# A change to a kernel

A Trainium2 kernel in raw Bass. Each change is traced through the code before it is run; then its result is given, and at the end why.

## The inputs

From the reference program:

~~~python
kernel_name = 'mk_flamingo_gated_d4_seqx_r4_87e1f9'
~~~

The reference program's inputs, by name, type and shape:

~~~text
x: float32 [2, 1024, 256]
ctx_1024: float32 [2, 77, 256]
mask_1x1xSxS2_ik0: int32 [1, 1, 1024, 77]
g_xattn: float32 [4]
g_ffn: float32 [4]
L0_xattn_Wq: float32 [256, 256]
L0_xattn_bq: float32 [256]
L0_xattn_Wk: float32 [256, 256]
L0_xattn_bk: float32 [256]
L0_xattn_Wv: float32 [256, 256]
L0_xattn_bv: float32 [256]
L0_xattn_Wo: float32 [256, 256]
L0_xattn_bo: float32 [256]
L0_ffn_gate_w: float32 [16, 256]
L0_ffn_Wg: float32 [16, 512, 256]
L0_ffn_Wu: float32 [16, 512, 256]
L0_ffn_Wd: float32 [16, 256, 512]
L0_ffn_Ws_g: float32 [512, 256]
L0_ffn_Ws_u: float32 [512, 256]
L0_ffn_Ws_d: float32 [256, 512]
L1_xattn_Wq: float32 [64, 256]
L1_xattn_bq: float32 [64]
L1_xattn_Wk: float32 [64, 256]
L1_xattn_bk: float32 [64]
L1_xattn_Wv: float32 [256, 256]
L1_xattn_bv: float32 [256]
L1_ffn_w1: float32 [1024, 256]
L1_ffn_conv_w: float32 [1024, 1, 3]
L1_ffn_conv_b: float32 [1024]
L1_ffn_w2: float32 [256, 1024]
L2_xattn_W: float32 [256, 256]
L2_xattn_b: float32 [256]
L2_ffn_w_up: float32 [1024, 256]
L2_ffn_w_down: float32 [256, 1024]
L3_xattn_w_q: float32 [256, 256]
L3_xattn_w_k: float32 [256, 256]
L3_xattn_w_v: float32 [256, 256]
L3_xattn_w_o: float32 [256, 256]
L3_ffn_wg: float32 [8, 256]
L3_ffn_w1: float32 [8, 512, 256]
L3_ffn_w3: float32 [8, 512, 256]
L3_ffn_w2: float32 [8, 256, 512]
~~~

## The kernel

This version passes the check below. Parts that the changes do not touch are left out, as marked.

~~~python
from contextlib import ExitStack
import numpy as np
import concourse.bass as bass
from concourse import mybir
F32 = mybir.dt.float32
F32R = mybir.dt.float32r
BF16 = mybir.dt.bfloat16
I32 = mybir.dt.int32
U32 = mybir.dt.uint32
ALU = mybir.AluOpType
ACT = mybir.ActivationFunctionType
AX = mybir.AxisListType
P = 128
B, S, D = 2, 1024, 256
NT = B * S // P
TB = S // P
# ... lines 17 to 22 stand in the diff
_made = []
class Steps:
    def __init__(self, sem, base=0):
        self.sem, self.base, self.n = sem, base, 0
    def did(self, ins):
        self.n += 1
        return ins.then_inc(self.sem, 1)
    def last(self):
        return self.base + self.n
class Core:
    pass
def sbuf(nc, ctx, name, shape, dt=F32):
    _used[name] = _used.get(name, 0) + 1
    name = f"{name}_{_used[name]}"
    return ctx.enter_context(nc.sbuf_tensor(name, shape, dt))
def semaphores(nc, ctx, prefix, names):
    made = [ctx.enter_context(nc.semaphore(prefix + n)) for n in names.split()]
    _made.extend(made)
    return made
def lasting_semaphores(nc, ctx, prefix, names):
    return [ctx.enter_context(nc.semaphore(prefix + n)) for n in names.split()]
# ... lines 44 to 50 left out
def load_and_constants(nc, ctx, K, ins):
    K.ps = ctx.enter_context(nc.psum_tensor("ps", [P, 8, 512], F32))
    K.x = sbuf(nc, ctx, "x_sb", [P, NT, D])
    K.xn = sbuf(nc, ctx, "xn_sb", [P, NT, D])
    K.ident = sbuf(nc, ctx, "ident", [P, P])
# ... lines 56 to 68 stand in the diff
    K.x_in = semaphores(nc, ctx, "x_in", "0 1")
    s_const, s_ctx, s_tr, s_dve = semaphores(nc, ctx, "load_", "const ctx tr dve")
    with nc.Block() as block:
        @block.sync
        def _(sp):
            sp.dma_start(K.ctx_nat[:, :, :], ins["ctx_1024"].rearrange("b k d -> k b d")).then_inc(s_ctx, 16)
            sp.dma_start(K.gate[:, :, :], ins["gates"].partition_broadcast(P)).then_inc(s_ctx, 16)
            for b in range(B):
                sp.dma_start(K.x[:, b * TB:(b + 1) * TB, :],
                             ins["x"][b].rearrange("(t p) d -> p t d", p=P)).then_inc(K.x_in[b], 16)
# ... lines 79 to 85 stand in the diff
            pool.memset(K.hpow[:, :], 0.5).then_inc(s_const, 1)
            pool.memset(K.zeros[:, :], 0.0).then_inc(s_const, 1)
# ... lines 88 to 100 stand in the diff
            pe.wait_ge(s_ctx, 32)
            for b in range(B):
                for k in range(KT):
                    m = pe.transpose(K.ps[:, 0, (k * B + b) * L:(k * B + b + 1) * L],
                                     K.ctx_nat[:, b, k * P:(k + 1) * P], K.ident[0:L, 0:L])
            m.then_inc(s_tr, 1)
        @block.scalar
        def _(act):
            act.wait_ge(s_ctx, 32)
            act.activation(K.gate[:, :, :], K.gate[:, :, :], ACT.Tanh).then_inc(s_dve, 1)
        @block.vector
        def _(dve):
            dve.wait_ge(s_const, 8)
# ... lines 114 to 119 stand in the diff
    def add(self, name, shape, src):
        t = sbuf(self.nc, self.ctx, "w_" + name, shape)
        self.loads.append((t[tuple([slice(None)] * len(shape))], src))
        return t
    def rows(self, name):
        src = self.ins[name].rearrange("(k p) o -> p k o", p=P)
        return self.add(name, list(src.shape), src)
    def experts(self, name):
        src = self.ins[name].rearrange("e (k p) o -> p e k o", p=P)
        t = sbuf(self.nc, self.ctx, "w_" + name, list(src.shape))
# ... lines 130 to 132 left out
    def same(self, name):
        return self.add(name, list(self.ins[name].shape), self.ins[name])
    def repeated(self, name, n=P):
        return self.add(name, [n, self.ins[name].shape[0]], self.ins[name].partition_broadcast(n))
class Norm:
    def __init__(self, nc, ctx, K, tag, loads, ternary=False, to_dram=None, prefetch=(), banks=range(8),
                 loaded=None):
        self.K, self.loads, self.ternary, self.to_dram, self.prefetch = K, loads, ternary, to_dram, prefetch
        self.banks = banks
        self.have_stats, K.have_stats = K.have_stats, True
        self.s_stat, self.s_vec, self.s_pow, self.rows, self.s_tr, self.turned, self.s_out, self.loaded = semaphores(
            nc, ctx, tag, "stat vec pow rows tr turned out weights")
        self.all_loaded = 16 * len(loads)
        if loaded is not None:
            self.loaded, self.all_loaded = loaded
    def bank(self, u):
        return self.banks[u % len(self.banks)]
    def vector(self, dve):
        K, nv, st, s_vec = self.K, self.K.nv, self.K.st, self.s_vec
# ... lines 152 to 183 left out
        with dve.Fori(0, NT) as t:
            dve.tensor_scalar(K.xn[:, t, :], K.x[:, t, :], nv[:, 3, bass.ds(t, 1)], scale[:, bass.ds(t, 1)],
                              ALU.subtract, ALU.mult).then_inc(self.rows, 1)
# ... lines 187 to 193 left out
    def sync(self, sp):
        for dst, src in self.loads:
            sp.dma_start(dst, src).then_inc(self.loaded, 16)
        for dst, src, sem in self.prefetch:
            sp.dma_start(dst, src).then_inc(sem, 16)
        if self.to_dram is not None:
            for q in range(4):
                sp.wait_ge(self.rows, 4 * (q + 1))
# ... lines 202 to 204 left out
        if self.loads:
            sp.wait_ge(self.loaded, self.all_loaded)
    def tensor(self, pe):
        K = self.K
        for t in range(NT):
            u = t // 2
            pe.wait_ge(self.rows, t + 1)
# ... lines 212 to 216 left out
            if t % 2:
                m.then_inc(self.s_tr, 1)
    def scalar(self, act):
        K = self.K
        for u in range(NT // 2):
# ... lines 222 to 240 stand in the diff
        pT = sbuf(nc, c, tag + "pT", [P, 2, NC, P])
        mx = sbuf(nc, c, tag + "mx", [P, 2, H])
# ... lines 243 to 258 stand in the diff
                norm.sync(sp)
                if mask is not None:
                    sp.dma_start(mi[:, :, :], mask.rearrange("(t p) k -> p t k", p=P)).then_inc(s_mask, 16)
            @block.tensor
            def _(pe):
# ... lines 264 to 293 stand in the diff
                    for r in which:
                        lo, hi = rounds[r]
                        if r != 1:
                            pe.wait_ge(pt_sb, b * 3 * TB + 3 * i + (r == 2) + 1)
                        for part in range(lo, hi):
                            n = rows[part]
                            m = pe.transpose(ps[0:n, 4 + r % 2, (part - lo) * P:(part - lo + 1) * P],
                                             pr[:, i % 2, part * P:part * P + n], K.ident[:, :])
                        m.then_inc(pt_ps, 1)
                def values(b, i):
                    pe.wait_ge(o_used, b * TB + i + 1)
# ... lines 305 to 313 stand in the diff
                    pe.wait_ge(on_ready, b * TB + i + 1)
                    pe.wait_ge(x_done, b * TB + i + 1)
                    for k in range(KT):
                        m = pe.transpose(ps[:, 7, k * P:(k + 1) * P], on[:, i % 2, k * P:(k + 1) * P], K.ident[:, :])
                    m.then_inc(oT_ps, 1)
                def project(b, i):
                    pe.wait_ge(oT_sb, b * TB + i + 1)
                    for k in range(KT):
                        m = pe.matmul(ps[:, 7, D:2 * D], oT[:, k * P:(k + 1) * P], wo[:, k, :],
# ... lines 323 to 334 stand in the diff
                    pe.wait_ge(s_set, SET)
                    pe.wait_ge(s_used, b * TB + 1)
                    scores(b, 0)
                    scores(b, 1)
                    for i in range(TB):
# ... lines 340 to 351 left out
            def _(act):
                act.wait_ge(norm.loaded, norm.all_loaded)
                act.wait_ge(s_kv, 1)
                for ct in range(KT):
                    if bk is None:
                        act.activation(kT[:, ct, :], ps[:, 4, ct * 256:ct * 256 + B * L], ACT.Copy).then_inc(s_kt, 1)
# ... lines 358 to 374 stand in the diff
                        dst = qT[:, n // 2, (n % 2) * 512:(n % 2 + 1) * 512]
                        if bq is None:
                            act.activation(dst, ps[:, n, :], ACT.Copy).then_inc(q_sb, 1)
                        else:
                            act.activation(dst, ps[:, n, :], ACT.Identity,
                                           bias=bq[:, n // 2:n // 2 + 1]).then_inc(q_sb, 1)
                    exps(b, 0)
                    for i in range(TB):
                        if i + 1 < TB:
                            exps(b, i + 1)
                        for r, (lo, hi) in enumerate(rounds):
                            if i and r == 2:
                                act.wait_ge(oT_ps, b * TB + i)
                                act.activation(oT[:, :], ps[:, 7, 0:D], ACT.Copy).then_inc(oT_sb, 1)
                            act.wait_ge(pt_ps, b * 3 * TB + 3 * i + r + 1)
                            if i >= 2 and r == 0:
                                act.wait_ge(o_ready, b * TB + i - 1)
                            if r < 2:
                                act.activation(pT[:, i % 2, lo:hi, :].rearrange("p a b -> p (a b)"),
                                               ps[:, 4 + r, :], ACT.Copy).then_inc(pt_sb, 1)
                            else:
                                act.activation(pT[:, i % 2, lo, :], ps[:, 4, 0:P], ACT.Copy)
                                act.activation(pT[0:rows[-1], i % 2, lo + 1, :], ps[0:rows[-1], 4, P:2 * P],
                                               ACT.Copy).then_inc(pt_sb, 1)
                    act.wait_ge(oT_ps, b * TB + TB)
# ... lines 400 to 449 stand in the diff
                    dve.wait_ge(s_ready, b * TB + i + 1)
                    if i >= 2:
# ... lines 452 to 481 stand in the diff
                                      rden[:, i % 2, :].unsqueeze(2).broadcast_to([P, H, HD]),
                                      ALU.mult).then_inc(on_ready, 1)
                    dve.wait_ge(on_ready, b * TB + i + 1)
# ... lines 485 to 495 stand in the diff
                    for i in range(TB):
                        if i + 2 < TB:
                            front(b, i + 2)
                        normalise(b, i)
                        if i:
                            residual(b, i - 1)
                    residual(b, TB - 1)
def sigmoid_attention(nc, ctx, K, tag, norm, layer, wqn, wk, wv, bq, bk, bv):
    QK = 64
    ps = K.ps
    with ExitStack() as c:
# ... lines 507 to 511 left out
        s_kv, s_kvb, s_a, s_ab, s_ps, s_z, s_y, s_x = semaphores(nc, c, tag, "kv kvb a ab s_ps z y x")
        gate = K.gate[:, 0, layer:layer + 1]
        groups = B * S // 512
        with nc.Block() as block:
# ... lines 516 to 522 left out
            def _(pe):
                pe.wait_ge(norm.loaded, norm.all_loaded)
# ... lines 525 to 531 left out
                m.then_inc(s_kv, 1)
# ... lines 533 to 566 left out
            def _(act):
                act.wait_ge(norm.loaded, norm.all_loaded)
                act.wait_ge(s_kv, 1)
                act.activation(kp[:, :], ps[0:QK, 0, 0:B * L], ACT.Identity, bias=bk[:, 0:1]).then_inc(s_kvb, 1)
                act.activation(v[:, :, :].rearrange("p b d -> p (b d)"), ps[0:L, 1, :], ACT.Copy).then_inc(s_kvb, 1)
                act.wait_ge(s_a, 1)
                act.activation(cb[:, :], ps[0:L, 3, 0:B], ACT.Copy, scale=QK ** -0.5).then_inc(s_ab, 1)
                act.activation(a[:, :, :], ps[:, 2, :].rearrange("p (k c) -> p k c", k=KT)[:, :, 0:B * L],
                               ACT.Copy).then_inc(s_ab, 1)
# ... lines 576 to 585 left out
            def _(dve):
                norm.vector(dve)
                dve.wait_ge(norm.rows, NT)
                for n in range(2 * groups):
                    dve.wait_ge(s_y, n + 1)
                    xt = K.x[:, 2 * n:2 * n + 2, :].rearrange("p t d -> p (t d)")
                    dve.scalar_tensor_tensor(xt, ps[:, 6 + n % 2, :], gate, xt, ALU.mult, ALU.add).then_inc(s_x, 1)
# ... lines 593 to 595 left out
def align_attention(nc, ctx, K, tag, norm, layer, wT, wn, bc):
    ps = K.ps
    with ExitStack() as c:
# ... lines 599 to 601 left out
        sm = sbuf(nc, c, tag + "sm", [P, 2, 4, L])
        pr = sbuf(nc, c, tag + "pr", [P, 2, 4, L])
        pT = sbuf(nc, c, tag + "pT", [L, 2, 512])
        vec = sbuf(nc, c, tag + "vec", [P, 2, 4, 4])
        s_e, s_eb, s_a, s_ab, s_ps, s_mx, s_sh, s_p, s_sum, s_c, s_tp, s_tb, s_y, s_x = semaphores(
            nc, c, tag, "e eb a ab s_ps mx sh p sum c tp tb y x")
        gate = K.gate[:, 0, layer:layer + 1]
        groups = B * S // 512
        with nc.Block() as block:
# ... lines 611 to 617 left out
            def _(pe):
                pe.wait_ge(norm.loaded, norm.all_loaded)
# ... lines 620 to 667 left out
            def _(act):
                act.wait_ge(norm.loaded, norm.all_loaded)
                act.wait_ge(s_e, 1)
                for e in range(KT):
                    act.activation(eo[:, e, :], ps[:, 0, e * 256:e * 256 + B * L], ACT.Identity,
                                   bias=bc[:, e:e + 1]).then_inc(s_eb, 1)
                act.wait_ge(s_a, 1)
                act.activation(cr[:, :], ps[0:1, 2, 0:B * L], ACT.Copy).then_inc(s_ab, 1)
                act.activation(a[:, :, :], ps[:, 1, :].rearrange("p (k c) -> p k c", k=KT)[:, :, 0:B * L],
                               ACT.Copy).then_inc(s_ab, 1)
# ... lines 678 to 689 left out
            def _(dve):
                norm.vector(dve)
                dve.wait_ge(norm.rows, NT)
                def front(g):
                    dve.wait_ge(s_ps, g + 1)
                    sc = ps[:, g % 2, 0:4 * L].rearrange("p (i k) -> p i k", i=4)
# ... lines 696 to 732 left out
def bitnet_ffn(nc, ctx, K, tag, norm, layer, w1, w2, cw, cbias):
    F = 1024
    FT = F // P
    ps = K.ps
    psb = [ps[:, k, :].bitcast(BF16) for k in range(8)]
    with ExitStack() as c:
# ... lines 739 to 746 left out
        wv = sbuf(nc, c, tag + "wv", [P, 4, 2])
# ... lines 748 to 755 left out
        qT = sbuf(nc, c, tag + "qT", [P, 2, F], BF16)
        part = sbuf(nc, c, tag + "part", [P, 2, 32])
# ... lines 758 to 761 left out
        gate = K.gate[:, 1, layer:layer + 1]
# ... lines 763 to 766 left out
        with nc.Block() as block:
# ... lines 768 to 782 left out
            def _(pe):
# ... lines 784 to 803 left out
                with pe.Fori(0, B) as b:
# ... lines 805 to 830 left out
                    def down(i):
# ... lines 832 to 848 left out
            def _(act):
# ... lines 850 to 855 left out
                for n, w in enumerate((w1, w2)):
                    act.activation(wt[:, n, :], w[:, :, :].rearrange("p k f -> p (k f)"), ACT.Identity,
                                   bias=magic[:, 0:1], scale=wv[:, 2, n:n + 1]).then_inc(s_wm, 1)
# ... lines 859 to 865 left out
                with act.Fori(0, B) as b:
# ... lines 867 to 878 left out
                    def scaled(i):
# ... lines 880 to 882 left out
                        act.activation(qf[:, i % 2, :], turned(i), ACT.Identity,
                                       bias=magic[:, 0:1], scale=tv[:, 3, i:i + 1]).then_inc(qf_sb, 1)
# ... lines 885 to 980 left out
def ternary_ffn(nc, ctx, K, tag, norm, layer, wu, wd):
    F = 1024
    FT = F // P
    W = 512
    NH = S // W
    ps = K.ps
    with ExitStack() as c:
# ... lines 988 to 990 left out
        wv = sbuf(nc, c, tag + "wv", [P, 4, 2])
# ... lines 992 to 999 left out
        part = sbuf(nc, c, tag + "part", [P, 2, 32])
        (s_part,) = semaphores(nc, c, tag, "part")
        s_set, s_sum, x_hi, x_lo, u_ps, h_sb, h_hi, h_lo, h_sq, q_step, q_ps, vstep, rms, y_ps, x_done = semaphores(
            nc, c, tag, "set sum x_hi x_lo u_ps h_sb h_hi h_lo h_sq q_step q_ps vstep rms y_ps xd")
        gate = K.gate[:, 1, layer:layer + 1]
# ... lines 1005 to 1124 left out
def expert_choice_ffn(nc, ctx, K, tag, norm, layer, gw, sg, su, sd, wg_d, wu_d, wd_d, xn_dram, acc_dram):
    E, F = 16, 512
# ... lines 1127 to 1129 left out
    W = 2 * P
    ps = K.ps
# ... lines 1132 to 1134 left out
    with ExitStack() as c:
        lg = sbuf(nc, c, tag + "lg", [P, NT, E])
        sc = sbuf(nc, c, tag + "sc", [P, TB, B, E])
# ... lines 1138 to 1161 left out
        gate = K.gate[:, 1, layer:layer + 1]
        with nc.Block() as block:
# ... lines 1164 to 1189 left out
            def _(pool):
# ... lines 1191 to 1193 left out
                pool.affine_select(out=boff[:, :], in_=boff[:, :], compare_op=ALU.is_ge, fill=0.0, base=-E,
                                   pattern=[[0, 1]], channel_multiplier=1).then_inc(off, 1)
# ... lines 1196 to 1237 left out
            def down(pe, n, p, w):
# ... lines 1239 to 1393 left out
def top2_ffn(nc, ctx, K, tag, norm, layer, gw, w1, w3, w2, n_weights, xn_dram, acc_dram, out):
    E, F, TOP = 8, 512, 2
    FT = F // P
    ps = K.ps
# ... lines 1398 to 1400 left out
    gate = K.gate[:, 1, layer:layer + 1]
    with ExitStack() as c:
# ... lines 1403 to 1406 left out
        with ExitStack() as r:
# ... lines 1408 to 1416 left out
            lo = sbuf(nc, r, tag + "lo", [P, TOP, NT])
# ... lines 1418 to 1435 left out
            with nc.Block() as block:
# ... lines 1437 to 1479 left out
                def _(pool):
# ... lines 1481 to 1486 left out
                    pool.affine_select(out=tri[:, :], in_=K.ones[:, :], compare_op=ALU.is_ge, fill=0.0, base=-1,
                                       pattern=[[1, P]], channel_multiplier=-1).then_inc(const, 1)
                @block.vector
                def _(dve):
# ... lines 1491 to 1553 left out
                    for n in range(TOP):
                        dve.tensor_tensor(in_lane[:, n, :, :], lo[:, n, :].unsqueeze(2).broadcast_to([P, NT, P]),
                                          lane[:, :].unsqueeze(1).broadcast_to([P, NT, P]), ALU.is_equal).then_inc(lane_rdy, 1)
# ... lines 1557 to 1566 left out
        with ExitStack() as r:
# ... lines 1568 to 1574 left out
            xt_ps, xt_sb, h1_ps, up_ps, silu, h_sb, ht_ps, ht_sb, y_ps, y_sb, yo_free, all_in, stored = semaphores(
                nc, r, tag, "xt_ps xt_sb h1_ps up_ps silu h_sb ht_ps ht_sb y_ps y_sb yo_free all_in stored")
            x_in, y_out = K.rows_taken, K.rows_given
            with nc.Block() as block:
                @block.gpsimd
                def _(pool):
                    def gather(j):
                        pool.indirect_dma_start(xs[j % 2][:, :], None, xn_dram[:, :],
                                                bass.IndirectOffsetOnAxis(ap=take[:, j:j + 1], axis=0)).then_inc(x_in[j % 2], 16)
                    for p in range(2):
                        gather(p)
                    pool.sem_inc(yo_free, 2)
# ... lines 1587 to 1589 left out
                    for j in range(NTILE):
# ... lines 1591 to 1594 left out
                        if j:
                            pool.wait_ge(y_out[(j - 1) % 2], 16 * ((j - 1) // 2 + 1))
                            pool.sem_inc(yo_free, 1)
# ... lines 1598 to 1602 left out
                    pool.sem_inc(all_in, 1)
                @block.sync
                def _(sp):
                    flat = out.rearrange("b s d -> (b s) d")
                    sp.wait_ge(all_in, 1)
                    for q in range(4):
                        rows = slice(q * B * S // 4, (q + 1) * B * S // 4)
                        sp.dma_start(flat[rows, :], acc_dram[rows, :]).then_inc(stored, 16)
                    sp.wait_ge(stored, 64)
                @block.tensor
                def _(pe):
# ... lines 1614 to 1654 left out
                    for sem in (ht_ps, y_ps):
                        pe.sem_inc(sem, 2)
# ... lines 1657 to 1670 left out
                def _(dve):
# ... lines 1672 to 1674 left out
                    def pair(k, last):
# ... lines 1676 to 1688 left out
                        for p in range(2):
# ... lines 1690 to 1692 left out
                            of_tile = weight[:, j:j + 1] if last else weight[:, bass.ds(j, 1)]
                            dve.tensor_scalar(yo[p][:, :], ps[:, Y_BANK[p], 0:D], of_tile, None, ALU.mult).then_inc(y_sb, 1)
                    dve.sem_inc(h_sb, 2)
                    dve.sem_inc(ht_sb, 2)
                    dve.sem_inc(y_sb, 2)
                    dve.sem_inc(xt_sb, 1)
                    copy_turned(0)
                    with dve.Fori(0, NPAIR - 1) as k:
                        pair(k, False)
                    pair(NPAIR - 1, True)
def flamingo(nc, ins, out):
    K = Core()
    with ExitStack() as ctx:
        load_and_constants(nc, ctx, K, ins)
        K.row_gathered = lasting_semaphores(nc, ctx, "row_gathered", "0 1")
        K.row_scattered = lasting_semaphores(nc, ctx, "row_scattered", "0 1")
        K.rows_taken = lasting_semaphores(nc, ctx, "rows_taken", "0 1")
        K.rows_given = lasting_semaphores(nc, ctx, "rows_given", "0 1")
        early = Weights(nc, ctx, ins)
        wq2, wk2, wv2 = early.same("L1_xattn_Wq"), early.rows("L1_xattn_Wk"), early.rows("L1_xattn_Wv")
        bq2, bk2, bv2 = early.same("L1_xattn_bq"), early.same("L1_xattn_bk"), early.repeated("L1_xattn_bv", 1)
        wT4, wn4, bc4 = early.rows("L2_xattn_W"), early.rows("L2_xattn_Wn"), early.same("L2_xattn_b")
        w6 = [early.rows("L3_xattn_w_" + n) for n in "qkvo"]
        (early_in,) = lasting_semaphores(nc, ctx, "early_", "in")
        all_early = (early_in, 16 * len(early.loads))
        def transposed_rows(sub):
            K.xnT = sbuf(nc, sub, "xnT_sb", [P, KT, B * S])
        with ExitStack() as sub:
            w = Weights(nc, sub, ins)
# ... lines 1722 to 1728 stand in the diff
        with ExitStack() as sub:
            w = Weights(nc, sub, ins)
            transposed_rows(sub)
            gw, sg, su, sd = (w.rows("L0_ffn_" + n) for n in ("gate_w", "Ws_g", "Ws_u", "Ws_d"))
# ... lines 1733 to 1737 left out
        with ExitStack() as sub:
            transposed_rows(sub)
            norm = Norm(nc, sub, K, "n2_", [], banks=range(4, 8), loaded=all_early)
            sigmoid_attention(nc, sub, K, "a2_", norm, 1, wq2, wk2, wv2, bq2, bk2, bv2)
        with ExitStack() as sub:
            w = Weights(nc, sub, ins)
            w1, w2 = w.rows("L1_ffn_w1"), w.rows("L1_ffn_w2")
            cw, cb = w.same("L1_ffn_conv_w"), w.same("L1_ffn_conv_b")
# ... lines 1746 to 1748 left out
        with ExitStack() as sub:
            transposed_rows(sub)
            norm = Norm(nc, sub, K, "n4_", [], banks=range(4, 8), loaded=all_early)
            align_attention(nc, sub, K, "a4_", norm, 2, wT4, wn4, bc4)
        with ExitStack() as sub:
            w = Weights(nc, sub, ins)
            transposed_rows(sub)
            wu, wd = w.rows("L2_ffn_w_up"), w.rows("L2_ffn_w_down")
# ... lines 1757 to 1760 left out
        (K.experts_in,) = semaphores(nc, ctx, "experts_", "in")
# ... lines 1762 to 1766 left out
        with ExitStack() as sub:
            w, down = Weights(nc, sub, ins), Weights(nc, sub, ins)
# ... lines 1769 to 1773 left out
            norm = Norm(nc, sub, K, "n7_", w.loads, banks=range(4, 8),
                        prefetch=[(dst, src, K.experts_in) for dst, src in down.loads])
            top2_ffn(nc, sub, K, "f7_", norm, 3, gw, w1, w3, w2, len(late.loads + down.loads), xn_dram, acc_dram, out)
def kernel(**inputs):
# ... lines 1778 to 1780 left out
    def laid(name):
# ... lines 1782 to 1788 left out
        if name in _COLUMNS:
            a = a.reshape(-1, P).T
        if name == "mask_1x1xSxS2_ik0":
            a = a.reshape(S, L)
        return np.ascontiguousarray(a)
    arrays = {n: laid(n) for n in _NAMES}
    arrays["L2_xattn_Wn"] = np.ascontiguousarray(np.asarray(inputs["L2_xattn_W"]))
    arrays["gates"] = np.stack([np.asarray(inputs["g_xattn"]), np.asarray(inputs["g_ffn"])])
    aps = {n: nc.dram_tensor("in_" + n, a.shape, mybir.dt.from_np(a.dtype), kind="ExternalInput").ap()
           for n, a in arrays.items()}
    out = nc.dram_tensor("out_x", (B, S, D), F32, kind="ExternalOutput").ap()
# ... lines 1800 to 1809 stand in the diff
~~~

## The check

Each version is built for the chip and then run in the instruction-level simulator with its race detector on. The run must end, and the outputs must be finite and agree with the reference within bounds. A version can fail by a data race, a semaphore race, a deadlock, NaN or inf, wrong values, a read of memory that it has not written, or a refusal by the build. The simulator fills memory that was never written with NaN and refuses most reads of bytes that still belong to an earlier tile.

## Change 1, to the kernel above

~~~diff
--- before.py
+++ after.py
@@ -17,6 +17,7 @@
 KT = D // P
 L = 77
 H, HD = 16, 16
+CHUNKS = -(-H * L // P)
 LN_EPS = 1e-5
 MAGIC = 1.5 * 2.0 ** 23
 _used = {}
@@ -56,13 +57,14 @@
     K.identb = sbuf(nc, ctx, "identb", [P, P], BF16)
     K.zeros = sbuf(nc, ctx, "zeros", [P, D])
     K.ones = sbuf(nc, ctx, "ones", [P, P])
-    K.shift = sbuf(nc, ctx, "shift", [P, 336])
-    K.headmask = sbuf(nc, ctx, "headmask", [P, 8])
+    K.headmask = sbuf(nc, ctx, "headmask", [P, 4])
+    K.own = sbuf(nc, ctx, "own", [P, CHUNKS * 3])
     K.npow = sbuf(nc, ctx, "npow", [P, NT])
     K.hpow = sbuf(nc, ctx, "hpow", [P, NT])
     K.gate = sbuf(nc, ctx, "gates", [P, 2, 4])
     K.ctx_nat = sbuf(nc, ctx, "ctx_nat", [L, B, D])
     K.ctxT = sbuf(nc, ctx, "ctxT", [P, KT, B * L])
+    K.ctxR = sbuf(nc, ctx, "ctxR", [P, KT, B, 3 * L])
     K.st = sbuf(nc, ctx, "bn_st", [P, NT, 6])
     K.nv = sbuf(nc, ctx, "norm_vec", [P, 10, NT])
     K.have_stats = False
@@ -79,7 +81,7 @@
         @block.gpsimd
         def _(pool):
             pool.memset(K.ident[:, :], 0.0).then_inc(s_const, 1)
-            pool.memset(K.shift[:, :], 0.0).then_inc(s_const, 1)
+            pool.memset(K.own[:, :], 1.0).then_inc(s_const, 1)
             pool.memset(K.headmask[:, :], HD ** -0.5).then_inc(s_const, 1)
             pool.memset(K.ones[:, :], 1.0).then_inc(s_const, 1)
             pool.memset(K.npow[:, :], -0.5).then_inc(s_const, 1)
@@ -88,13 +90,25 @@
             pool.wait_ge(s_const, 7)
             pool.affine_select(out=K.ident[:, :], in_=K.ident[:, :], compare_op=ALU.not_equal, fill=1.0, base=0,
                                pattern=[[-1, P]], channel_multiplier=1).then_inc(s_const, 1)
-            pool.affine_select(out=K.shift[:, :], in_=K.shift[:, :], compare_op=ALU.not_equal, fill=1.0, base=P,
-                               pattern=[[-1, 336]], channel_multiplier=1).then_inc(s_const, 1)
-            pool.affine_select(out=K.headmask[:, :], in_=K.headmask[:, :], compare_op=ALU.is_ge, fill=0.0, base=0,
-                               pattern=[[-HD, 8]], channel_multiplier=1).then_inc(s_const, 1)
-            pool.wait_ge(s_const, 10)
-            pool.affine_select(out=K.headmask[:, :], in_=K.headmask[:, :], compare_op=ALU.is_ge, fill=0.0,
-                               base=HD - 1, pattern=[[HD, 8]], channel_multiplier=-1).then_inc(s_const, 1)
+            for half in range(2):
+                own = K.headmask[half * 64:(half + 1) * 64, :]
+                pool.affine_select(out=own, in_=own, compare_op=ALU.is_ge, fill=0.0, base=0,
+                                   pattern=[[-HD, 4]], channel_multiplier=1).then_inc(s_const, 1)
+            for c in range(CHUNKS):
+                own = K.own[:, 3 * c:3 * c + 3]
+                pool.affine_select(out=own, in_=own, compare_op=ALU.is_ge, fill=0.0,
+                                   base=c * P - min(c * P // L, H - 3) * L,
+                                   pattern=[[-L, 3]], channel_multiplier=1).then_inc(s_const, 1)
+            pool.wait_ge(s_const, 10 + CHUNKS)
+            for half in range(2):
+                own = K.headmask[half * 64:(half + 1) * 64, :]
+                pool.affine_select(out=own, in_=own, compare_op=ALU.is_ge, fill=0.0,
+                                   base=HD - 1, pattern=[[HD, 4]], channel_multiplier=-1).then_inc(s_const, 1)
+            for c in range(CHUNKS):
+                own = K.own[:, 3 * c:3 * c + 3]
+                pool.affine_select(out=own, in_=own, compare_op=ALU.is_ge, fill=0.0,
+                                   base=L - 1 - c * P + min(c * P // L, H - 3) * L,
+                                   pattern=[[L, 3]], channel_multiplier=-1).then_inc(s_const, 1)
         @block.tensor
         def _(pe):
             pe.wait_ge(s_const, 8)
@@ -114,6 +128,9 @@
             dve.tensor_copy(K.identb[:, :], K.ident[:, :]).then_inc(s_dve, 1)
             dve.wait_ge(s_tr, 1)
             dve.tensor_copy(K.ctxT[:, :, :].rearrange("p k c -> p (k c)"), K.ps[:, 0, 0:KT * B * L]).then_inc(s_dve, 1)
+            dve.tensor_copy(K.ctxR[:, :, :, :].rearrange("p k b (r l) -> p (k b) r l", r=3),
+                            K.ps[:, 0, 0:KT * B * L].rearrange("p (n l) -> p n l", l=L).unsqueeze(2)
+                            .broadcast_to([P, KT * B, 3, L])).then_inc(s_dve, 1)
 class Weights:
     def __init__(self, nc, ctx, ins):
         self.nc, self.ctx, self.ins, self.loads = nc, ctx, ins, []
@@ -222,19 +239,19 @@
             act.wait_ge(self.s_tr, u + 1)
             act.activation(K.xnT[:, :, 2 * u * P:(2 * u + 2) * P],
                            K.ps[:, self.bank(u), :].rearrange("p (k c) -> p k c", k=KT), ACT.Copy).then_inc(self.turned, 1)
-def multihead(nc, ctx, K, tag, norm, layer, wq, wk, wv, wo, bq=None, bk=None, bv=None, bo=None, mask=None):
+def multihead(nc, ctx, K, tag, norm, layer, wq, wk, wv, wo, bq=None, bk=None, bvc=None, bo=None, mask=None):
     NC = -(-H * L // P)
     HV = HD + 1
-    heads = [sorted({r // L for r in range(c * P, min((c + 1) * P, H * L))}) for c in range(NC)]
+    first = [min(c * P // L, H - 3) for c in range(NC)]
     rows = [min(P, H * L - c * P) for c in range(NC)]
     G4 = 4 * L
+    RG = 64
     rounds = [(0, 4), (4, 8), (8, NC)]
     ps = K.ps
     with ExitStack() as c:
         kT = sbuf(nc, c, tag + "kT", [P, KT, B * L])
-        kblk = sbuf(nc, c, tag + "kblk", [P, B, KT, 8 * L])
-        vaug = sbuf(nc, c, tag + "vaug", [L, B, H, HV])
-        vblk = sbuf(nc, c, tag + "vblk", [P, B, NC * 3 * HV])
+        kblk = sbuf(nc, c, tag + "kblk", [P, B, KT, G4])
+        vblk = sbuf(nc, c, tag + "vblk", [P, B, NC, 3, HV])
         qT = sbuf(nc, c, tag + "qT", [P, KT, S])
         sm = sbuf(nc, c, tag + "sm", [P, 2, H * L])
         pr = sbuf(nc, c, tag + "pr", [P, 2, H * L])
@@ -243,16 +260,18 @@
         rden = sbuf(nc, c, tag + "rden", [P, 2, H])
         on = sbuf(nc, c, tag + "on", [P, 2, D])
         oT = sbuf(nc, c, tag + "oT", [P, D])
-        gbo = sbuf(nc, c, tag + "gbo", [P, D])
+        if bo is not None:
+            gbo = sbuf(nc, c, tag + "gbo", [P, D])
+            bvb = sbuf(nc, c, tag + "bvb", [P, KT, P])
         if mask is not None:
             mi = sbuf(nc, c, tag + "mi", [P, TB, L], I32)
-            mf = sbuf(nc, c, tag + "mf", [P, TB, L])
-        (s_mask, s_kv, s_kt, s_ones, s_set, s_bias, s_vb, s_vc, q_ps, q_sb, s_ready, s_used, sh_step, mx_ready, p_in, p_ready, pt_ps, pt_sb,
-         o_ready, n_step, o_used, on_ready, oT_ps, oT_sb, y_ready, x_done) = semaphores(
-            nc, ctx, tag, "mask kv kt ones set bias vb vc q_ps q_sb s_ready s_used sh_step mx_ready p_in p_ready pt_ps pt_sb "
-            "o_ready n_step o_used on_ready oT_ps oT_sb y_ready x_done")
+            mb = sbuf(nc, c, tag + "mb", [P, TB, L], BF16)
+        (s_mask, s_kv, s_kt, s_vc, s_set, s_bvb, s_bo, s_bias, q_ps, q_sb, s_ready, s_used, sh_step, p_in, p_ready,
+         pt_ps, pt_sb, o_ready, n_step, o_used, on_ready, oT_ps, oT_sb, y_ready, x_done) = semaphores(
+            nc, ctx, tag, "mask kv kt vc set bvb bo bias q_ps q_sb s_ready s_used sh_step p_in p_ready "
+            "pt_ps pt_sb o_ready n_step o_used on_ready oT_ps oT_sb y_ready x_done")
         gate = K.gate[:, 0, layer:layer + 1]
-        SET = B * KT + B
+        SET = B * KT + 2 * B + (mask is not None)
         with nc.Block() as block:
             @block.sync
             def _(sp):
@@ -264,30 +283,34 @@
                 pe.wait_ge(norm.loaded, norm.all_loaded)
                 for ct in range(KT):
                     for k in range(KT):
-                        pe.matmul(ps[:, 4, ct * 256:ct * 256 + B * L], wk[:, k, ct * P:(ct + 1) * P],
-                                  K.ctxT[:, k, :], start=(k == 0), stop=(k == KT - 1))
-                for b in range(B):
-                    for k in range(KT):
-                        m = pe.matmul(ps[0:L, 5, b * D:(b + 1) * D], K.ctxT[:, k, b * L:(b + 1) * L],
-                                      wv[:, k, :], start=(k == 0), stop=(k == KT - 1 and bv is None))
-                    if bv is not None:
-                        m = pe.matmul(ps[0:L, 5, b * D:(b + 1) * D], K.ones[0:1, 0:L], bv[0:1, :], start=False, stop=True)
+                        m = pe.matmul(ps[:, 4, ct * 256:ct * 256 + B * L], wk[:, k, ct * P:(ct + 1) * P],
+                                      K.ctxT[:, k, :], start=(k == 0), stop=(k == KT - 1))
                 m.then_inc(s_kv, 1)
-                pe.wait_ge(s_vb, B)
                 for b in range(B):
                     for part in range(NC):
-                        for j, h in enumerate(heads[part]):
-                            down = h * L - part * P
-                            m = pe.matmul(ps[:, 6 + b, (3 * part + j) * HV:(3 * part + j + 1) * HV],
-                                          K.shift[0:L, P - down:2 * P - down], vaug[:, b, h, :],
-                                          start=True, stop=True)
-                m.then_inc(s_vc, 1)
+                        lo = part * P % L
+                        for k in range(KT):
+                            m = pe.matmul(ps[:, 6 + b, part * 3 * HD:(part + 1) * 3 * HD], K.ctxR[:, k, b, lo:lo + P],
+                                          wv[:, k, first[part] * HD:(first[part] + 3) * HD],
+                                          start=(k == 0), stop=(k == KT - 1))
+                    m.then_inc(s_vc, 1)
+                if bo is not None:
+                    pe.wait_ge(s_bvb, 1)
+                    for k in range(KT):
+                        m = pe.matmul(ps[:, 5, 0:D], bvb[:, k, :], wo[:, k, :], start=(k == 0), stop=(k == KT - 1))
+                    m.then_inc(s_bo, 1)
                 norm.tensor(pe)
                 def scores(b, i):
                     pe.wait_ge(s_used, b * TB + i + 1)
                     for g in range(4):
-                        m = pe.matmul(ps[:, g, 0:G4], qT[:, g // 2, i * P:(i + 1) * P],
-                                      kblk[:, b, g // 2, (g % 2) * G4:(g % 2 + 1) * G4], start=True, stop=True)
+                        r = slice(g % 2 * RG, (g % 2 + 1) * RG)
+                        m = pe.matmul(ps[:, g, 0:G4], qT[r, g // 2, i * P:(i + 1) * P], kblk[r, b, g // 2, :],
+                                      start=True, stop=(mask is None), skip_group_check=True)
+                    if mask is not None:
+                        for g in range(4):
+                            m = pe.matmul(ps[:, g, 0:G4].rearrange("p (h k) -> p h k", h=4), K.identb[:, :],
+                                          mb[:, i, :].unsqueeze(1).broadcast_to([P, 4, L]),
+                                          start=False, stop=True, skip_group_check=True)
                     m.then_inc(s_ready, 1)
                 def turn(b, i, which):
                     pe.wait_ge(p_ready, b * TB + i + 1)
@@ -305,9 +328,9 @@
                     for r, (lo, hi) in enumerate(rounds):
                         pe.wait_ge(pt_sb, b * 3 * TB + 3 * i + r + 2)
                         for part in range(lo, hi):
-                            n, hs = rows[part], heads[part]
-                            m = pe.matmul(ps[:, 6, hs[0] * HV:(hs[-1] + 1) * HV], pT[0:n, i % 2, part, :],
-                                          vblk[0:n, b, 3 * part * HV:(3 * part + len(hs)) * HV],
+                            n, h = rows[part], first[part]
+                            m = pe.matmul(ps[:, 6, h * HV:(h + 3) * HV], pT[0:n, i % 2, part, :],
+                                          vblk[0:n, b, part, :, :].rearrange("p j c -> p (j c)"),
                                           start=(part == 0), stop=(part == NC - 1), skip_group_check=True)
                     m.then_inc(o_ready, 1)
                 def turn_heads(b, i):
@@ -323,12 +346,12 @@
                                       start=(k == 0), stop=(k == KT - 1))
                     m.then_inc(y_ready, 1)
                 pe.wait_ge(norm.turned, NT // 2)
-                with pe.Fori(0, B) as b:
+                for b in range(B):
                     pe.wait_ge(x_done, b * TB + 1)
                     for n in range(4):
                         for k in range(KT):
                             m = pe.matmul(ps[:, n, :], wq[:, k, (n // 2) * P:(n // 2 + 1) * P],
-                                          K.xnT[:, k, bass.ds(b * S + (n % 2) * 512, 512)],
+                                          K.xnT[:, k, b * S + (n % 2) * 512:b * S + (n % 2 + 1) * 512],
                                           start=(k == 0), stop=(k == KT - 1))
                         m.then_inc(q_ps, 1)
                     pe.wait_ge(q_sb, b * 4 + 4)
@@ -358,17 +381,13 @@
                     else:
                         act.activation(kT[:, ct, :], ps[:, 4, ct * 256:ct * 256 + B * L], ACT.Identity,
                                        bias=bk[:, ct:ct + 1]).then_inc(s_kt, 1)
-                act.wait_ge(s_ones, 1)
-                for b in range(B):
-                    act.activation(vaug[:, b, :, 0:HD], ps[0:L, 5, b * D:(b + 1) * D].rearrange("p (h c) -> p h c", h=H),
-                                   ACT.Copy).then_inc(s_vb, 1)
                 norm.scalar(act)
                 def exps(b, i):
                     act.wait_ge(p_in, b * TB + i + 1)
                     if i >= 2:
                         act.wait_ge(pt_ps, b * 3 * TB + 3 * (i - 1))
                     act.activation(pr[:, i % 2, :], sm[:, i % 2, :], ACT.Exp).then_inc(p_ready, 1)
-                with act.Fori(0, B) as b:
+                for b in range(B):
                     act.wait_ge(x_done, b * TB + 1)
                     for n in range(4):
                         act.wait_ge(q_ps, b * 4 + n + 1)
@@ -400,50 +419,45 @@
                     act.activation(oT[:, :], ps[:, 7, 0:D], ACT.Copy).then_inc(oT_sb, 1)
             @block.gpsimd
             def _(pool):
-                pool.memset(vaug[:, :, :, :], 1.0).then_inc(s_ones, 1)
                 norm.gpsimd(pool)
-                pool.wait_ge(norm.loaded, norm.all_loaded)
-                pool.wait_ge(norm.rows, NT)
                 if bo is not None:
-                    pool.tensor_tensor(gbo[:, :], bo[:, :], gate.broadcast_to([P, D]), ALU.mult).then_inc(s_bias, 1)
-                    pool.wait_ge(s_bias, 1)
+                    pool.wait_ge(s_bias, 2)
+                    pool.wait_ge(s_set, SET)
+                    pool.wait_ge(norm.rows, NT)
                     pool.tensor_tensor(K.x[:, :, :], K.x[:, :, :],
                                        gbo[:, :].unsqueeze(1).broadcast_to([P, NT, D]), ALU.add).then_inc(s_bias, 1)
             @block.vector
             def _(dve):
                 norm.vector(dve)
-                dve.wait_ge(norm.rows, NT)
                 dve.wait_ge(norm.loaded, norm.all_loaded)
                 s = Steps(s_set)
+                if bo is not None:
+                    dve.tensor_copy(bvb[:, :, :], bvc[:, :].unsqueeze(2).broadcast_to([P, KT, P])).then_inc(s_bvb, 1)
                 dve.wait_ge(s_kt, KT)
                 dve.sem_inc(x_done, 1)
                 for b in range(B):
                     for ct in range(KT):
                         s.did(dve.tensor_tensor(
-                            kblk[:, b, ct, :].rearrange("p (h k) -> p h k", h=8),
-                            kT[:, ct, b * L:(b + 1) * L].unsqueeze(1).broadcast_to([P, 8, L]),
-                            K.headmask[:, :].unsqueeze(2).broadcast_to([P, 8, L]), ALU.mult))
+                            kblk[:, b, ct, :].rearrange("p (h k) -> p h k", h=4),
+                            kT[:, ct, b * L:(b + 1) * L].unsqueeze(1).broadcast_to([P, 4, L]),
+                            K.headmask[:, :].unsqueeze(2).broadcast_to([P, 4, L]), ALU.mult))
                 if mask is not None:
                     dve.wait_ge(s_mask, 16)
-                    dve.tensor_scalar(mf[:, :, :], mi[:, :, :], 0, -3e38, ALU.is_equal, ALU.mult).then_inc(n_step, 1)
-                    dve.wait_ge(n_step, 1)
-                dve.wait_ge(s_vc, 1)
-                W = NC * 3 * HV
-                used = [3 * part * HV + n for part in range(NC) for n in range(len(heads[part]) * HV)]
-                full = used == list(range(len(used)))
+                    s.did(dve.tensor_scalar(mb[:, :, :], mi[:, :, :], 0, -3e38, ALU.is_equal, ALU.mult))
                 for b in range(B):
-                    if full:
-                        s.did(dve.tensor_copy(vblk[:, b, 0:len(used)], ps[:, 6 + b, 0:len(used)]))
-                    else:
-                        for part in range(NC):
-                            lo, n = 3 * part * HV, len(heads[part]) * HV
-                            m = dve.tensor_copy(vblk[:, b, lo:lo + n], ps[:, 6 + b, lo:lo + n])
-                            if part == NC - 1:
-                                s.did(m)
+                    dve.wait_ge(s_vc, b + 1)
+                    s.did(dve.tensor_tensor(vblk[:, b, :, :, 0:HD].rearrange("p c j d -> p (c j) d"),
+                                            ps[:, 6 + b, 0:NC * 3 * HD].rearrange("p (c d) -> p c d", d=HD),
+                                            K.own[:, :].unsqueeze(2).broadcast_to([P, NC * 3, HD]), ALU.mult))
+                    s.did(dve.tensor_copy(vblk[:, b, :, :, HD].rearrange("p c j -> p (c j)"), K.own[:, :]))
+                if bo is not None:
+                    dve.wait_ge(s_bo, 1)
+                    dve.tensor_tensor(gbo[:, :], ps[:, 5, 0:D], bo[:, :], ALU.add).then_inc(s_bias, 1)
+                    dve.wait_ge(s_bias, 1)
+                    dve.tensor_scalar(gbo[:, :], gbo[:, :], gate, None, ALU.mult).then_inc(s_bias, 1)
                 dve.wait_ge(s_set, s.last())
                 assert s.last() == SET
-                if bo is not None:
-                    dve.wait_ge(s_bias, 2)
+                dve.wait_ge(norm.rows, NT)
                 for free in (s_used, pt_sb, o_used):
                     dve.sem_inc(free, 1)
                 def front(b, i):
@@ -452,30 +466,18 @@
                         dve.wait_ge(p_ready, b * TB + i - 1)
                     sc = ps[:, 0:4, 0:G4].rearrange("p g (h k) -> p g h k", h=4)
                     smt = sm[:, i % 2, :].rearrange("p (g h k) -> p g h k", g=4, h=4)
-                    sm2 = sm[:, i % 2, :].rearrange("p (h k) -> p h k", h=H)
-                    mxt = mx[:, i % 2, :]
-                    if mask is not None:
-                        dve.tensor_tensor(sm[:, i % 2, :].rearrange("p (g c) -> p g c", g=4).rearrange("p g (h k) -> p g h k", h=4),
-                                          sc, mf[:, i, :].unsqueeze(1).unsqueeze(1).broadcast_to([P, 4, 4, L]),
-                                          ALU.add).then_inc(s_used, 1)
-                        dve.wait_ge(s_used, b * TB + i + 2)
-                        dve.tensor_reduce(mxt, sm2, AX.X, ALU.max).then_inc(sh_step, 1)
-                        dve.wait_ge(sh_step, b * TB + i + 1)
-                        dve.tensor_tensor(sm2, sm2, mxt.unsqueeze(2).broadcast_to([P, H, L]),
-                                          ALU.subtract).then_inc(p_in, 1)
-                    else:
-                        dve.tensor_reduce(mxt.rearrange("p (g h) -> p g h", g=4), sc, AX.X, ALU.max).then_inc(sh_step, 1)
-                        dve.wait_ge(sh_step, b * TB + i + 1)
-                        m = dve.tensor_tensor(smt, sc, mxt.rearrange("p (g h) -> p g h", g=4).unsqueeze(3)
-                                              .broadcast_to([P, 4, 4, L]), ALU.subtract)
-                        m.then_inc(p_in, 1)
-                        dve.wait_ge(p_in, b * TB + i + 1)
-                        dve.sem_inc(s_used, 1)
+                    mxt = mx[:, i % 2, :].rearrange("p (g h) -> p g h", g=4)
+                    dve.tensor_reduce(mxt, sc, AX.X, ALU.max).then_inc(sh_step, 1)
+                    dve.wait_ge(sh_step, b * TB + i + 1)
+                    dve.tensor_tensor(smt, sc, mxt.unsqueeze(3).broadcast_to([P, 4, 4, L]),
+                                      ALU.subtract).then_inc(p_in, 1)
+                    dve.wait_ge(p_in, b * TB + i + 1)
+                    dve.sem_inc(s_used, 1)
                 def normalise(b, i):
                     o = ps[:, 6, 0:H * HV].rearrange("p (h c) -> p h c", h=H)
                     dve.wait_ge(o_ready, b * TB + i + 1)
-                    dve.reciprocal(rden[:, i % 2, :], o[:, :, HD]).then_inc(mx_ready, 1)
-                    dve.wait_ge(mx_ready, b * TB + i + 1)
+                    dve.reciprocal(rden[:, i % 2, :], o[:, :, HD]).then_inc(n_step, 1)
+                    dve.wait_ge(n_step, b * TB + i + 1)
                     if i >= 2:
                         dve.wait_ge(oT_ps, b * TB + i - 1)
                     dve.tensor_tensor(on[:, i % 2, :].rearrange("p (h c) -> p h c", h=H), o[:, :, 0:HD],
@@ -485,11 +487,13 @@
                     dve.sem_inc(o_used, 1)
                 def residual(b, i):
                     dve.wait_ge(y_ready, b * TB + i + 1)
+                    if bo is not None:
+                        dve.wait_ge(s_bias, 3)
                     xt = K.x[:, b * TB + i, :]
                     dve.scalar_tensor_tensor(xt, ps[:, 7, D:2 * D], gate, xt, ALU.mult, ALU.add).then_inc(x_done, 1)
                     dve.wait_ge(x_done, b * TB + i + 2)
                     dve.bn_stats(K.st[:, b * TB + i, :], xt)
-                with dve.Fori(0, B) as b:
+                for b in range(B):
                     dve.wait_ge(x_done, b * TB + 1)
                     front(b, 0)
                     front(b, 1)
@@ -1722,7 +1726,7 @@
             transposed_rows(sub)
             wq, wk, wv, wo = (w.rows("L0_xattn_W" + n) for n in "qkvo")
             bq, bk = w.same("L0_xattn_bq"), w.same("L0_xattn_bk")
-            bv, bo = w.repeated("L0_xattn_bv", 1), w.repeated("L0_xattn_bo")
+            bv, bo = w.same("L0_xattn_bv"), w.repeated("L0_xattn_bo")
             norm = Norm(nc, sub, K, "n0_", w.loads, banks=range(4),
                         prefetch=[(dst, src, early_in) for dst, src in early.loads])
             multihead(nc, sub, K, "a0_", norm, 0, wq, wk, wv, wo, bq, bk, bv, bo, mask=ins["mask_1x1xSxS2_ik0"])
@@ -1800,10 +1804,10 @@
     flamingo(nc, aps, out)
     r = _run(nc, [{"in_" + n: a for n, a in arrays.items()}], core_ids=[0])
     return r.results[0]["out_x"]
-_COLUMNS = ("L0_xattn_bq", "L0_xattn_bk", "L1_ffn_conv_b", "L2_xattn_b")
+_COLUMNS = ("L0_xattn_bq", "L0_xattn_bk", "L0_xattn_bv", "L1_ffn_conv_b", "L2_xattn_b")
 _FLIP = ("L3_ffn_wg", "L3_ffn_w1", "L3_ffn_w3", "L3_ffn_w2", "L0_ffn_gate_w", "L0_ffn_Ws_g", "L0_ffn_Ws_u", "L0_ffn_Ws_d", "L0_ffn_Wg", "L0_ffn_Wu", "L0_ffn_Wd",
          "L0_xattn_Wq", "L0_xattn_Wk", "L0_xattn_Wv", "L0_xattn_Wo", "L1_xattn_Wk", "L1_xattn_Wv",
          "L1_ffn_w1", "L1_ffn_w2", "L2_xattn_W", "L2_ffn_w_up", "L2_ffn_w_down",
          "L3_xattn_w_q", "L3_xattn_w_k", "L3_xattn_w_v", "L3_xattn_w_o")
-_NAMES = ("x", "ctx_1024", "mask_1x1xSxS2_ik0", "L0_xattn_bv", "L0_xattn_bo", "L1_xattn_Wq",
+_NAMES = ("x", "ctx_1024", "mask_1x1xSxS2_ik0", "L0_xattn_bo", "L1_xattn_Wq",
           "L1_xattn_bq", "L1_xattn_bk", "L1_xattn_bv", "L1_ffn_conv_w") + _COLUMNS + _FLIP
~~~

### Trace

1. The hunks in order.
- `CHUNKS` = ceil(1232/128) = 10.
- `K.shift` goes; `K.headmask` becomes [P,4]; `K.own` [P,30] and `K.ctxR` [P,2,2,231] arrive.
- `K.own` is set to 1.0.
- New `affine_select` passes on `headmask` halves and `own`; the wait becomes `10 + CHUNKS`.
- VectorE fills `ctxR` from bank 0.
- `multihead`: `first`, `RG`; `kblk` halves; `vblk` is [P,B,10,3,17]; `vaug` goes.
- `gbo`, `bvb`, bf16 `mb`; `s_ones`, `s_vb`, `mx_ready` go; `s_bvb`, `s_bo` arrive; `SET` changes.
- TensorE: V into banks 6 and 7, bias into bank 5, 64-row score matmuls and mask matmuls into banks 0 to 3.
- `values` writes three heads per part.
- TensorE loop unrolled.
- ScalarE loses the `vaug` copies; loop unrolled.
- GpSimd and VectorE set-up rewritten.
- `front` keeps the unmasked path; `normalise` uses `n_step`.
- `residual` waits `s_bias` 3; loop unrolled.
- `bv` is loaded with `same`.
- `L0_xattn_bv` moves to `_COLUMNS`.

2. `s_const`. Seven memsets, `ident` gives 8, two `headmask` halves give 10, ten `own` passes give 20 = `10 + CHUNKS`. Does the second pass read what the first wrote without a wait? `pool.wait_ge(s_const, 10 + CHUNKS)` stands between them, and only the full first pass reaches 20. The passes after `ident` touch disjoint tensors or columns.

3. `headmask`. With p counted from the slice's first partition, the passes keep p − 16j ≥ 0 and 15 + 16j − p ≥ 0, so column j holds 0.25 on 16 partitions per half. On whether the channel index is relative to the slice, the Trainium skill does not say; counted absolutely, the upper half would be all zero. That point stays open.

4. `own`. `first` = 0, 1, 3, 4, 6, 8, 9, 11, 13, 13. With r = 128c + p the passes keep (first+j)·77 ≤ r ≤ (first+j)·77 + 76. Chunk 0: rows 0 to 127 are heads 0, 1. Chunk 4: rows 512 to 639 are heads 6, 7, 8. Chunk 9: rows 1152 to 1231 are heads 14, 15, inside 13 to 15. Every used row has exactly one owner.

5. V matmuls. `lo = part * P % L` gives 0, 51, 25, 76, … , 74 for part 9; the largest end is 76 + 128 = 204 ≤ 231. Column lo + p of `ctxR` is key r mod 77. Output columns end at 480 ≤ 512; `wv` columns end at 16·16 = 256. Can a later `start=True` spoil an earlier group in the bank? The Trainium skill (PSUM — Partial Sum Buffer) says the first matmul clears bits, not data, and each group finishes both k before the next opens, so the sums stand.

6. Banks in set-up. `s_kv` now fires after the K matmuls: ScalarE reads bank 4 while TensorE writes 6, 7, 5. VectorE reads bank 6 after `s_vc` 1 while TensorE is on bank 7, and bank 7 after `s_vc` 2. Bank 5 is read after `dve.wait_ge(s_bo, 1)`. That read is not counted in `SET`; can `turn` overwrite bank 5 first? `dve.wait_ge(s_bias, 1)` precedes `dve.sem_inc(free, 1)`, and TensorE passes `pe.wait_ge(s_used, b * TB + 1)` before any `turn`. The removed `s_vb` wait also put ScalarE's bank 4 reads ahead of TensorE; now `s_kt` precedes the `kblk` steps and `pe.wait_ge(s_set, SET)` covers it. Layer 0's norm uses `range(4)`; layer 3's `Norm` line is left out.

7. `SET`. Steps: 4 `kblk`, 1 `mb`, 4 `vblk` = 9 = 4 + 4 + 1; without a mask 8 = 8. Only VectorE increments it. The two `vblk` writes cover d 0 to 15 and d 16, disjoint and together complete.

8. Deadlock? TensorE waits `s_bvb` before `norm.tensor`. VectorE issues `bvb` after `norm.vector` and `norm.loaded`; the printed end of `norm.vector` needs nothing from TensorE, and its middle is left out. `s_kt` comes from ScalarE ahead of `norm.scalar`. `s_vc` and `s_bo` follow on TensorE with no further VectorE dependency. GpSimd waits only on VectorE counts. No cycle forms among the printed waits.

9. Bias. `bvc` is [128, 2] through `_COLUMNS`; `bvb[:, k, :]` repeats channel 128k + p over 128 columns, so bank 5 holds bv·Wo on every partition. Softmax rows sum to one, so gate·(bv·Wo + bo) equals the removed path. `s_bias` goes 1, 2 by VectorE, each before the next reader, and 3 by GpSimd after `pool.wait_ge(s_bias, 2)`. The add into `K.x` follows `pool.wait_ge(norm.rows, NT)`, and `residual` waits 3 before touching `xt`. The dropped `pool.wait_ge(norm.loaded…)` guarded `bo`, which VectorE now reads behind its own wait. GpSimd has no PSUM operand.

10. Scores. g = 0: partitions 0 to 63, ct 0, heads 0 to 3, bank 0. g = 1: partitions 64 to 127, heads 4 to 7, bank 1. g = 3: heads 12 to 15, bank 3. Both operands start on the same partition, 0 or 64. The Trainium skill (PSUM — Partial Sum Buffer) reports a collision for two row tiles of one tiling mode writing one bank; here each tile has its own bank. The mask matmuls are full 128-row matmuls into the same banks; the Trainium skill (TensorE: Matmul & The Clock Gate) states that matmuls start and complete in program order, so they add onto finished scores whose bits are set, columns 0 to 307.

11. Mask values. −3e38 is finite in bf16; the identity product gives it once plus zeros; score − max stays finite and `Exp` gives 0. `mb` is written after `s_mask` 16 and read after `s_set`. `s_ready` rides on the last mask matmul.

12. `values`. Part 0 starts and writes columns 0 to 50; part 1 writes 17 to 67, adding on 17 to 50 and overwriting beyond; parts 8 and 9 write 221 to 271. All 272 columns are covered, and foreign heads receive zeros from `own`. Column `HD` sums the probabilities once.

13. `front` and `normalise`. `s_used` starts at 1 and rises after `p_in`: scores(0,1) waits 2, scores(1,0) waits 9, reached after front(0,7). `n_step` has lost the mask increment and counts 1 to 16 against `b * TB + i + 1`. Unrolling keeps every wait value. Moving `dve.wait_ge(norm.rows, NT)` later leaves `bvb`, `kblk`, `mb`, `vblk` and, with `bo`, `gbo` ahead of it, none of which touch norm data, and TensorE still waits `norm.turned` before reading `xnT`.

14. Space. Lasting SBUF grows by 3696 + 120 − 1344 − 16 = 2456 bytes per partition; the feed-forward allocations are left out, so no total can be formed.

15. Weighing. No printed line gives a certain fault. Open possibilities, in order met: a space refusal or an objection to the mixed fp32 and bf16 group, then the channel origin of step 3. The riskiest new access is VectorE's uncounted read of bank 5, closed by `dve.wait_ge(s_bias, 1)` ahead of the `s_used` release. The version is expected to pass.

Verdict before the run: it passes the check (chance of passing: 70 in 100).

### Result

The version failed with a data race.

~~~text
RaceCondition: Serialization hazard (Pool instruction with Q7 core 4 reading SBUF partitions 64-79 then Pool instruction with Q7 core 0 reading SBUF partitions 64-79): the earlier instruction is Pool instruction #13 and engine Pool is only synchronized with Pool instructions through #11 when the current instruction issues; two Q7 cores both reading, or both writing, the same 16 SBUF partitions at the same time can corrupt data and hang the Pool engine (seen on trn2 hardware). Make the Pool engine wait for the earlier instruction's completion before it issues the current one.
Earlier instruction:
I-66 :  PL TensorScalarAffineSelect out=[dt.float32@ident_1_set:[[128, 128], [1, 128]]] in=[R[Pool_val_1065353216_67], dt.float32@ident_1_set:[[128, 128], [1, 128]]] base=0 pattern=[[-1, 128]] channel_multiplier=1 compare_op=AluOpType.not_equal fill_value=nan  update:S[load_const]++1
Current instruction:
I-70 :  PL TensorScalarAffineSelect out=[dt.float32@headmask_1_set+256:[[4, 64], [1, 4]]] in=[R[Pool_zero], dt.float32@headmask_1_set+256:[[4, 64], [1, 4]]] base=0 pattern=[[-16, 4]] channel_multiplier=1 compare_op=AluOpType.is_ge fill_value=nan  update:S[load_const]++1
~~~

## Trying a fix

The message sets Pool #13, the `ident` select over 128 partitions, against the select on `headmask` from partition 64. Q7 cores are counted from the operand's start partition, so core 4 serves partitions 64-79 in the first and core 0 in the second, and Pool is synchronized only through #11. `pool.wait_ge(s_const, 7)` covers the memsets alone. Change 1 set this off with `K.headmask[half * 64:(half + 1) * 64, :]`. The same slip stands where full-width `own` selects follow the upper half, in both passes. This repair supplies waits around the upper-half selects: 8 before the halves, 10 before the first `own` pass, and, from 20, 22 before the second. `pool.wait_ge(s_const, 10 + CHUNKS)` already guards the return to halves. Waits keep the two-half mask as designed.

~~~diff
--- before.py
+++ after.py
@@ -91,8 +91,10 @@
             pool.affine_select(out=K.ident[:, :], in_=K.ident[:, :], compare_op=ALU.not_equal, fill=1.0, base=0,
                                pattern=[[-1, P]], channel_multiplier=1).then_inc(s_const, 1)
+            pool.wait_ge(s_const, 8)
             for half in range(2):
                 own = K.headmask[half * 64:(half + 1) * 64, :]
                 pool.affine_select(out=own, in_=own, compare_op=ALU.is_ge, fill=0.0, base=0,
                                    pattern=[[-HD, 4]], channel_multiplier=1).then_inc(s_const, 1)
+            pool.wait_ge(s_const, 10)
             for c in range(CHUNKS):
                 own = K.own[:, 3 * c:3 * c + 3]
@@ -105,4 +107,5 @@
                 pool.affine_select(out=own, in_=own, compare_op=ALU.is_ge, fill=0.0,
                                    base=HD - 1, pattern=[[HD, 4]], channel_multiplier=-1).then_inc(s_const, 1)
+            pool.wait_ge(s_const, 12 + CHUNKS)
             for c in range(CHUNKS):
                 own = K.own[:, 3 * c:3 * c + 3]
~~~

Every switch between full-width and upper-half selects now waits for all earlier increments: 8, 10, 20 and 22. Each count is reached by instructions already issued, so the new waits cannot deadlock, and the final total is unchanged. The two halves touch different partitions and need no wait between them. No space is added. The remaining risk is a hidden fault further on: the channel origin on the upper half, the mixed matmul group, or a left-out line. A pass is likely. Chance of passing: 80 in 100.

The patched version passed the check.

The run confirms that the waits at 8, 10 and `12 + CHUNKS` clear the race on a patched version that was not run on a chip. They cure the fault and keep the two-half mask. No run tested a wait alone. The wait at 8 stands ahead of `half` = 0, which keeps the core mapping of `ident`, so it gives up that overlap. It could stand just before `half` = 1. No other printed place needs mending.

## Why change 1 failed

The rule comes from the message: two Q7 cores must not both read, or both write, the same 16 partitions at once. It holds even on different tensors. The Trainium skill (GPSIMD Engine Reference) says that consecutive Pool instructions are no barrier between cores.

The earlier kernel also ran selects back to back, but all started at partition 0, so each core kept its partitions.

The trace in hindsight. Step 2 closed on "The passes after `ident` touch disjoint tensors or columns." The bytes are disjoint, though the two `headmask` halves differ by partitions and share their tensor and columns. The step assumed that only shared bytes matter between Pool instructions. Step 3 saw the slice at partition 64 and asked only about the channel index. Neither step asked which Q7 core serves it, or what orders it against its neighbours.

The printed code shows the sign: in the first pass the `half` = 1 select starts at partition 64, and no wait parts it from the 128-partition select on `ident` before it or from those on `own` after it.

Step 15's "No printed line gives a certain fault" is therefore false, and it named the wrong riskiest access. The counts in steps 2, 4, 5, 7, 12, 13 and 14 hold on recount. The patched version leaves `ctxR` and the mixed fp32 and bf16 group in place, and neither was refused. It also keeps the sliced selects. By step 3 an absolute channel index would have zeroed the upper half of the mask, so the pass bears out the relative reading in the simulator.

To carry over. When a change gives a GpSimd instruction an operand that starts at a partition other than 0, check whether an earlier or later GpSimd instruction, not only the adjacent one, covers the same partitions from another start with no completion wait between them, even on a different tensor.
